# A change to a kernel

A Trainium2 kernel in raw Bass. Each change is traced through the code before it is run; then its result is given, and at the end why.

## The inputs

From the reference program:

~~~python
kernel_name = 'mk_prb_d2_jaxref_r8_a70e6d'
~~~

The reference program's inputs, by name, type and shape:

~~~text
L0_attn_x: float32 [16, 512, 128]
L0_attn_norm_w: float32 [128]
L0_attn_Wq: float32 [128, 128]
L0_attn_Wk: float32 [128, 64]
L0_attn_Wv: float32 [128, 64]
L0_attn_Wo: float32 [128, 128]
L0_attn_gate: float32 []
L0_attn_log_temperature: float32 []
L0_ffn_Wr: float32 [128, 16]
L0_ffn_br: float32 [16]
L0_ffn_W1: float32 [16, 128, 256]
L0_ffn_b1: float32 [16, 256]
L0_ffn_W2: float32 [16, 256, 128]
L0_ffn_b2: float32 [16, 128]
L1_attn_w_q: float32 [128, 128]
L1_attn_w_k: float32 [128, 32]
L1_attn_w_v: float32 [128, 32]
L1_attn_w_o: float32 [128, 128]
L1_attn_g: float32 [128]
L1_ffn_router_w: float32 [8, 128]
L1_ffn_gate_w: float32 [8, 352, 128]
L1_ffn_up_w: float32 [8, 352, 128]
L1_ffn_down_w: float32 [8, 128, 352]
~~~

## The kernel

This version passes the check below. Parts that the changes do not touch are left out, as marked.

~~~python
from contextlib import ExitStack
import numpy as np
import concourse.bass as bass
from concourse import mybir
F32 = mybir.dt.float32
BF16 = mybir.dt.bfloat16
U32 = mybir.dt.uint32
ALU = mybir.AluOpType
ACT = mybir.ActivationFunctionType
AX = mybir.AxisListType.X
P = 128
D = 128
NB, L = 16, 512
T = NB * L
NT = L // P
# ... lines 16 to 22 left out
E1, F1 = 8, 352
FC1 = 3
QKV1 = D + 2 * KV1 * DH1
PRJ1 = QKV1 + E1
GRP = 2 * P
# ... lines 28 to 33 stand in the diff
    def at(self, b):
        self.base, self.n = b * self.per, 0
    def link(self, ins):
        self.n += 1
        ins.then_inc(self.sem, 1)
        self.eng.wait_ge(self.sem, self.base + self.n)
    def link_apart(self, ins):
        self.n += 1
        ins.then_inc(self.sem, 1)
        self.eng.wait_ge(self.sem, self.base + self.n)
        passed(self.eng, self.passed)
    def end(self):
        assert self.n == self.per, (self.sem, self.n, self.per)
def passed(eng, count):
    eng.sem_inc(count, 1)
def allocators(nc, ctx):
    taken = []
    def clear():
        with nc.Block() as block:
            @block.gpsimd
            def _(pool):
                for num in sorted(taken):
                    if num - 1 not in taken:
                        end = next(n for n in range(num, 999) if n not in taken)
                        pool.sem_clear(range(num, end))
    ctx.callback(lambda: clear() if taken else None)
    def sb(name, shape, dt=F32):
        return ctx.enter_context(nc.sbuf_tensor(name, shape, dt))
    def ps(name, shape, dt=F32):
        return ctx.enter_context(nc.psum_tensor(name, shape, dt))
    def sem(name):
        s = ctx.enter_context(nc.semaphore(name))
        taken.append(s.num)
        return s
    return sb, ps, sem
def setup(nc, k, i):
    with ExitStack() as ctx:
        sb, ps, sem = allocators(nc, ctx)
# ... lines 72 to 78 left out
        with nc.Block() as block:
            @block.sync
            def _(sp):
                sp.dma_start(w0[:], i["w0cat"]).then_inc(loaded, 16)
                sp.dma_start(w1[:], i["w1cat"]).then_inc(loaded, 16)
                sp.dma_start(k.wo0[:], i["L0_attn_Wo"]).then_inc(loaded, 16)
                sp.dma_start(k.wo1[:], i["L1_attn_w_o"]).then_inc(loaded, 16)
                sp.dma_start(g0[:], i["norms"]).then_inc(loaded, 16)
                sp.dma_start(k.gate[:], i["gate"]).then_inc(loaded, 16)
                sp.dma_start(k.temp[:], i["logt"]).then_inc(loaded, 16)
                sp.dma_start(k.br0[:], i["br0"]).then_inc(loaded, 16)
                sp.wait_ge(loaded, 8 * 16)
            @block.gpsimd
            def _(pool):
                nc.gpsimd.memset(k.ident_b[:], 0.0)
                nc.gpsimd.memset(k.causal[:], 0.0)
# ... lines 95 to 100 stand in the diff
                                        base=0, pattern=[[-1, P]], channel_multiplier=1).then_inc(pool_made, 1)
                nc.gpsimd.affine_select(out=k.ident_b[:], in_=k.ident_b[:], compare_op=ALU.not_equal, fill=1.0,
                                        base=0, pattern=[[-1, P]], channel_multiplier=1)
                nc.gpsimd.affine_select(out=k.causal[:], in_=k.causal[:], compare_op=ALU.is_ge, fill=-1e30,
                                        base=0, pattern=[[1, P]], channel_multiplier=-1)
                nc.gpsimd.affine_select(out=k.tri[:], in_=k.tri[:], compare_op=ALU.is_gt, fill=0.0,
                                        base=0, pattern=[[1, P]], channel_multiplier=-1).then_inc(pool_made, 1)
                nc.gpsimd.memset(k.ones_b[:], 1.0)
                nc.gpsimd.memset(k.ones_f[:], 1.0)
                nc.gpsimd.memset(k.zeros[:], 0.0).then_inc(pool_made, 1)
            @block.scalar
            def _(act):
                act.wait_ge(loaded, 8 * 16)
                nc.scalar.activation(k.temp[:, 1:2], k.temp[:, 0:1], ACT.Exp).then_inc(act_made, 1)
            @block.vector
            def _(dve):
                dve.wait_ge(loaded, 8 * 16)
                nc.vector.tensor_scalar(k.w0[:, 0:QKV0], w0[:, 0:QKV0], g0[:, 0:1], None, ALU.mult)
                nc.vector.tensor_scalar(k.w1[:, 0:QKV1], w1[:, 0:QKV1], g0[:, 1:2], None, ALU.mult)
# ... lines 120 to 125 stand in the diff
                nc.vector.tensor_scalar(k.run1[:], k.iota[:, 0:E1], float(REG), None, ALU.mult)
                dve.wait_ge(act_made, 1)
                nc.vector.tensor_scalar(k.temp[:, 2:3], k.temp[:, 1:2], -1.0, 80.0, ALU.mult, ALU.add).then_inc(dve_made, 1)
                dve.wait_ge(dve_made, 2)
                nc.vector.tensor_scalar(k.temp[:, 3:4], k.temp[:, 2:3], 0.0, None, ALU.min)
def batch(i, o):
    return 2 * i + o, i + o // 2, o % 2
# ... lines 133 to 143 left out
def layer0_attention(nc, k, x_d, base_d, meta_d, xs_d):
    with ExitStack() as ctx:
        sb, ps, sem = allocators(nc, ctx)
        x = sb("a_x", [P, 2, NT, D])
        xn = sb("a_xn", [P, 2, NT, D])
        xs = sb("a_xs", [P, 2, NT, D])
# ... lines 150 to 169 left out
        bs = sb("a_bs", [P, 2, NT, D])
# ... lines 171 to 182 left out
        meta = sb("a_meta", [P, 2, 4 * NT], U32)
# ... lines 184 to 196 left out
        scattered = k.scattered0
        meta_out = [sem(f"a_meta_out{p}") for p in range(2)]
# ... lines 199 to 201 left out
        dve_ln, dve_qkv, dve_main, pool_ln, pool_fac = (sem(f"a_{n}") for n in ("dve_ln", "dve_qkv", "dve_main", "pool_ln", "pool_fac"))
        with nc.Block() as block:
            @block.vector
            def _(dve):
                nc.vector.memset(kz[:], 0.0).then_inc(x_used, 2)
                nc.vector.memset(ss[:], 0.0)
                nc.vector.memset(mv[:], 0.0).then_inc(exp_done, 2)
                nc.vector.memset(stats[:], 0.0).then_inc(pv_tile, 2 * NT)
                nc.vector.memset(rs[:], 0.0).then_inc(wo_used, 2)
        with nc.Block() as block:
            @block.sync
            def _(sp):
                def load(i, o):
                    b, h, p = batch(i, o)
                    sp.wait_ge(x_used, b + 1)
                    passed(sp, k.passed_sp)
                    sp.dma_start(x[:, p], x_d[bass.ds(b * L, L), :].rearrange("(t p) d -> p t d", p=P)).then_inc(x_in[p], 16)
# ... lines 219 to 223 left out
                def store_base(i, o):
                    b, h, p = batch(i, o)
                    sp.wait_ge(wo_used, b + 3)
                    passed(sp, k.passed_sp)
                    sp.dma_start(base_d[bass.ds(b * L, L), :].rearrange("(t p) d -> p t d", p=P), bs[:, p]).then_inc(base_out[p], 16)
                def body(i, o):
                    prev, nxt, nxt2, nxt3 = flags(i, o)
# ... lines 231 to 245 left out
            def _(dve):
# ... lines 247 to 392 left out
            def _(pool):
# ... lines 394 to 436 left out
                def body(i, o):
                    prev, nxt, nxt2, nxt3 = flags(i, o)
# ... lines 439 to 453 left out
            def _(act):
# ... lines 455 to 490 left out
                def body(i, o):
                    prev, nxt, nxt2, nxt3 = flags(i, o)
# ... lines 493 to 521 left out
            def _(pe):
# ... lines 523 to 592 left out
                def body(i, o):
                    prev, nxt, nxt2, nxt3 = flags(i, o)
# ... lines 595 to 632 left out
                output(0, NB - 1)
PRO_DVE_A = 11
# ... lines 635 to 642 stand in the diff
        self.causal = sb("causal", [P, P], BF16)
        self.tri = sb("tri", [P, P], BF16)
# ... lines 645 to 650 stand in the diff
        self.w0 = sb("w0", [P, PRJ0])
# ... lines 652 to 657 left out
        self.run0 = sb("run0", [P, E0])
# ... lines 659 to 665 stand in the diff
        sb, ps, sem = allocators(nc, ctx)
        chain, fill_ready, zero_out = sem(name + "_chain"), sem(name + "_fill"), sem(name + "_zero")
        fill = sb(name + "_fill", [P, n_exp], U32)
        cnt = sb(name + "_cnt", [P, n_exp])
# ... lines 670 to 673 left out
        before = sb(name + "_before", [P, n_exp])
# ... lines 675 to 679 left out
        live = sb(name + "_live", [P, n_grp])
        with nc.Block() as block:
            def zero_tails(eng, experts):
                eng.wait_ge(fill_ready, 1)
# ... lines 684 to 696 stand in the diff
                c = Chain(dve, chain, 0)
                c.at(0)
                nc.vector.tensor_copy(fill[:], run[:]).then_inc(fill_ready, 1)
# ... lines 700 to 715 left out
                c.link(nc.vector.tensor_reduce(experts[:], begun[:], AX, ALU.add))
                c.link(nc.vector.tensor_reduce(moved[:, 0], move[:], AX, ALU.add))
                nc.vector.tensor_scalar(k.table[:, 0:n_grp, 1], experts[:], float(P), -float(P), ALU.mult, ALU.add)
# ... lines 719 to 731 stand in the diff
        x = sb(name + "_x", [P, NBUF, GT, D])
        w = sb(name + "_w", [P, NBUF, wcols])
        xT = sb(name + "_xT", [P, 2, GRP])
        g = sb(name + "_g", [P, 2, GRP])
        h = sb(name + "_h", [P, 2, chunks, GRP])
        y = sb(name + "_y", [P, NBUF, GT, D])
# ... lines 738 to 751 stand in the diff
            def _(sp):
                def load(j, i, q):
                    row = sp.value_load(k.table[0:1, bass.ds(j, 1), 0], min_val=0, max_val=rows)
# ... lines 755 to 782 stand in the diff
                    j = NBUF * i + q
                    if not (final and q >= NBUF - 2):
                        rows_of(j + 2, i + (q + 2) // NBUF, (q + 2) % NBUF)
                    if not (final and q >= NBUF - 1):
                        up(j + 1, i + (q + 1) // NBUF, (q + 1) % NBUF)
                    down(j, i, q)
                rows_of(0, 0, 0)
                rows_of(1, 0, 1)
                up(0, 0, 0)
                for q in range(NBUF):
                    turn(0, q)
                with eng.Fori(1, last) as i:
                    for q in range(NBUF):
# ... lines 796 to 801 stand in the diff
                    pe.wait_ge(x_in[q], 16 * (i + 1))
                    if not isinstance(j, int) or j >= 2:
                        pe.wait_ge(xT_sb, j - 1)
                    for t in range(GT):
                        last = nc.tensor.transpose(ps_x[q % 2][:, t * P:(t + 1) * P], x[:, q, t, :], k.ident[:])
                    last.then_inc(xT_ps, 1)
                def up(j, i, q):
# ... lines 809 to 818 left out
                def down(j, i, q):
                    pe.wait_ge(h_sb, chunks * (j + 1))
                    if not isinstance(j, int) or j >= 2:
                        pe.wait_ge(y_sb, j - 1)
# ... lines 823 to 827 left out
                    last.then_inc(y_ps, 1)
# ... lines 829 to 836 stand in the diff
                    for c in range(chunks):
# ... lines 838 to 847 left out
                def load_weights(j, q):
                    row = act.value_load(k.table[0:1, bass.ds(j, 1), 1], min_val=0, max_val=(n_exp - 1) * P)
# ... lines 850 to 856 stand in the diff
                    static = isinstance(i, int)
                    if static and i == 0 and q == 0:
                        return
# ... lines 860 to 869 stand in the diff
                    dve.wait_ge(xT_ps, j + 1)
                    if not isinstance(j, int) or j >= 2:
                        dve.wait_ge(h_ps, chunks * (j - 1))
                    nc.vector.tensor_copy(xT[:, q % 2, :], ps_x[q % 2][:, 0:GRP]).then_inc(xT_sb, 1)
                def up(j, i, q):
                    if not gated:
                        return
                    if not isinstance(j, int) or j >= 2:
                        dve.wait_ge(y_ps, j - 1)
                    for c in range(chunks):
                        u = (q * chunks + c) % 4
                        dve.wait_ge(g_sb, chunks * j + c + 1)
# ... lines 882 to 891 stand in the diff
                        nc.vector.tensor_tensor(y[:, q], src, b2, ALU.add).then_inc(y_sb, 1)
                pipeline(dve, rows_of, up, down)
TERMS = 9
SROW = TERMS * DH1
# ... lines 896 to 902 stand in the diff
        xb = sb("c_xb", [P, 2, NT, D])
        mt = sb("c_mt", [P, 2, 4 * NT], U32)
        gy = sb("c_gy", [P, 2, 2 * NT, D])
# ... lines 906 to 916 left out
        rf = sb("c_rf", [P, NT, DH1])
# ... lines 918 to 936 left out
        rcp = sb("c_rcp", [P, NT, HL])
# ... lines 938 to 944 stand in the diff
        oh = sb("c_oh", [P, NT, E1])
        ohb = sb("c_ohb", [P, NT, E1], BF16)
        pos = sb("c_pos", [P, NT, E1])
        ohp = sb("c_ohp", [P, NT, E1])
        slotf = sb("c_slotf", [P, NT])
        sl = sb("c_sl", [P, 2, NT], U32)
        ps_mx = [ps(f"c_ps_mx{n}", [P, L]) for n in range(2)]
        ps_e = ps("c_ps_e", [P, 2, 2, L])
        ps_v = ps("c_ps_v", [P, L])
# ... lines 954 to 963 stand in the diff
            "kT_ps", "kT_sb", "kr_r", "km_r", "kl_r", "kb_r", "qT_ps", "qT_sb", "qr_r", "qm_r", "ql_r")
        (mx_ps, mx_done, mt_ps, sh_ready, s_ps, exp_done, pv, ov_sb, ot_ps, ot_sb, sT_ps, sT_sb, wo_ps, wo_sb,
# ... lines 966 to 973 stand in the diff
                def load(i, o):
                    b, h, p = batch(i, o)
                    if not (isinstance(b, int) and b < 2):
                        sp.wait_ge(comb_done, b - 1)
                        passed(sp, k.passed_sp)
                    sp.dma_start(xb[:, p], base_d[bass.ds(b * L, L), :].rearrange("(t p) d -> p t d", p=P)).then_inc(base_in[p], 16)
                    sp.dma_start(mt[:, p], meta_d[bass.ds(b * P, P), :]).then_inc(meta_in[p], 16)
                def k_stack(i, o):
# ... lines 982 to 991 left out
                    for dst in (kmx, kex):
                        for a in range(3):
                            sp.dma_start(dst[3 * DH1 * a:3 * DH1 * (a + 1), p], kb[:]).then_inc(k_in[p], 16)
                def q_stack(i, o):
# ... lines 996 to 998 left out
                    for t in range(TERMS):
                        sp.dma_start(qst[DH1 * t:DH1 * (t + 1), p], qp[:, t // 3, :]).then_inc(q_in[p], 16)
                def shift(i, o, g):
                    b, h, p = batch(i, o)
                    sp.wait_ge(sh_ready, 4 * b + g + 1)
                    passed(sp, k.passed_sp)
# ... lines 1005 to 1020 stand in the diff
                    if nxt:
                        k_stack(i, o + 1)
# ... lines 1023 to 1033 stand in the diff
                load(0, 0)
                load(0, 1)
                sp.dma_start(rf[:], rf_d.rearrange("(t p) d -> p t d", p=P)).then_inc(const_in, 16)
                sp.wait_ge(made, 3)
                sp.dma_start(kex[SROW:SROW + 2], ones2[:]).then_inc(const_in, 16)
# ... lines 1039 to 1051 stand in the diff
                    b, h, p = batch(i, o)
                    pool.wait_ge(meta_in[p], 16 * (h + 1))
                    if not (isinstance(b, int) and b < 2):
                        pool.wait_ge(comb_done, b - 1)
                    passed(pool, k.passed_pool)
                    for n in range(2 * NT):
                        nc.gpsimd.indirect_dma_start(
                            gy[:, p, n, :], None, ys_d,
                            bass.IndirectOffsetOnAxis(ap=mt[:, p, n:n + 1], axis=0)).then_inc(gathered[p], 16)
                def combine(ln, i, o):
                    b, h, p = batch(i, o)
                    ln.at(b)
                    pool.wait_ge(gathered[p], 16 * 2 * NT * (h + 1))
                    pool.wait_ge(base_in[p], 16 * (h + 1))
# ... lines 1066 to 1070 left out
                    nc.gpsimd.tensor_tensor(x1[:, p], gsum[:], xb[:, p], ALU.add).then_inc(comb_done, 1)
                def norms(ln, i, o):
# ... lines 1073 to 1084 left out
                    nc.gpsimd.tensor_tensor(tmp4[:, 1], r2[:, p], r2[:, p], ALU.mult).then_inc(rstd_ready, 1)
# ... lines 1086 to 1099 left out
                def v_rows(i, o):
                    b, h, p = batch(i, o)
                    pool.wait_ge(prj_sb, NT * (b + 1))
                    pool.wait_ge(pv, 16 * (b - 1) + 2 if not (isinstance(b, int) and b < 1) else 2)
# ... lines 1104 to 1106 left out
                def parts(i, o):
# ... lines 1108 to 1110 left out
                    nc.gpsimd.tensor_tensor(kr[:], k32[:], kh[:], ALU.subtract).then_inc(kr_ready, 1)
                    pool.wait_ge(qT_sb, b + 1)
                    pool.wait_ge(qm_ready, b)
                    nc.gpsimd.tensor_tensor(qr[:], q32[:], qp[:, 0, :], ALU.subtract).then_inc(qr_ready, 1)
                    pool.wait_ge(km_ready, b + 1)
                    pool.wait_ge(kb_ready, b)
                    nc.gpsimd.tensor_tensor(kl[:], kr[:], km[:], ALU.subtract).then_inc(kl_ready, 1)
                    pool.wait_ge(qm_ready, b + 1)
                    nc.gpsimd.tensor_tensor(qp[:, 2, :], qr[:], qp[:, 1, :], ALU.subtract).then_inc(ql_ready, 1)
                def residual(i, o):
# ... lines 1121 to 1123 left out
                    pool.wait_ge(wo_sb, b)
                    nc.gpsimd.tensor_tensor(sx[:], sall[:], xr[:, p], ALU.add).then_inc(sx_ready, 1)
                def scatter(i, o):
                    b, h, p = batch(i, o)
                    pool.wait_ge(slot_ready, b + 1)
                    passed(pool, k.passed_pool)
                    for t in range(NT):
# ... lines 1131 to 1136 stand in the diff
                    if nxt:
                        parts(i, o + 1)
                        v_rows(i, o + 1)
                    if prev:
# ... lines 1141 to 1146 stand in the diff
                    if nxt3:
                        gather(i, o + 3)
                    if nxt2:
                        rotate(i, o + 2)
                gather(0, 0)
                nc.gpsimd.memset(kex[:], 0.0).then_inc(made, 1)
                nc.gpsimd.memset(qk[:], 0.0).then_inc(pv, 2)
                nc.gpsimd.memset(vp[:], 0.0).then_inc(vp_made, 1)
                combine(ln, 0, 0)
                norms(ln, 0, 0)
                pool.wait_ge(vp_made, 1)
                nc.gpsimd.memset(vp[:, :, :, :, DH1:DH1 + 1], 1.0).then_inc(vp_made, 1)
                pool.wait_ge(const_in, 32)
                pool.wait_ge(vp_made, 2)
# ... lines 1161 to 1166 left out
                scatter(0, 0)
                gather(0, 2)
# ... lines 1169 to 1176 stand in the diff
                    b, h, p = batch(i, o)
                    gs = 16 * b + s
# ... lines 1179 to 1188 left out
                def xT_copy(i, o):
# ... lines 1190 to 1192 left out
                    nc.scalar.activation(xnT[:], ps_j[:], ACT.Copy).then_inc(xT_sb, 1)
# ... lines 1194 to 1210 left out
                def qT_copy(i, o):
                    b, h, p = batch(i, o)
                    _, hq, pq = batch(i, o + 1)
# ... lines 1214 to 1224 left out
                def body(i, o):
                    prev, nxt, nxt2, nxt3 = flags(i, o)
# ... lines 1227 to 1255 left out
            def _(dve):
# ... lines 1257 to 1263 left out
                def shifts(i, o, g):
                    b, h, p = batch(i, o)
                    dve.wait_ge(mt_ps, 4 * b + g + 1)
                    if not (isinstance(b, int) and 4 * b + g < 2):
                        dve.wait_ge(sh_in[g % 2], 32 * (2 * b + g // 2))
                    src = ps_j[0:NT * HL, 0:P]
                    nc.vector.tensor_scalar(shb[:, g % 2, 0, :], src, -1.0, None, ALU.mult).then_inc(dve_sh, 1)
                    dve.wait_ge(dve_sh, 4 * b + g + 1)
                    nc.vector.scalar_tensor_tensor(shb[:, g % 2, 1, :], src, -1.0, shb[:, g % 2, 0, :],
                                                   ALU.mult, ALU.subtract).then_inc(sh_ready, 1)
                def normalise(i, o, g):
                    b, h, p = batch(i, o)
                    dve.wait_ge(ot_ps, 4 * b + g + 1)
                    src = ps_j[:].rearrange("p (t h c) -> p t h c", t=NT, h=HL)
# ... lines 1278 to 1280 left out
                    nc.vector.reciprocal(rcp[:], src[:, :, :, DH1]).then_inc(dve_ot, 1)
                    dve.wait_ge(dve_ot, 4 * b + g + 1)
                    nc.vector.tensor_tensor(sall[:, :, 32 * g:32 * (g + 1)].rearrange("p t (h d) -> p t h d", h=HL),
                                            src[:, :, :, 0:DH1], rcp[:].unsqueeze(3).to_broadcast([P, NT, HL, DH1]),
                                            ALU.mult).then_inc(ot_sb, 1)
                def output(i, o):
# ... lines 1287 to 1295 stand in the diff
                        dve.wait_ge(sx_ready, b - 1)
                    dve.wait_ge(comb_done, b + 1)
# ... lines 1298 to 1303 left out
                def k_join(i, o):
                    b, h, p = batch(i, o)
                    _, hq, pq = batch(i, o + 1)
                    if not (isinstance(b, int) and b < 1):
                        dve.wait_ge(k_in[pq], 16 * 6 * hq)
# ... lines 1309 to 1337 left out
                def slots(i, o):
# ... lines 1339 to 1346 left out
                    dve.wait_ge(rank_used, b + 1)
# ... lines 1348 to 1354 stand in the diff
                def statistics(i, o):
                    b, h, p = batch(i, o)
                    ln.at(b)
# ... lines 1358 to 1366 left out
                def normal_rows(i, o):
                    b, h, p = batch(i, o)
                    dve.wait_ge(rstd_ready, b + 1)
                    dve.wait_ge(scattered[p], 16 * NT * h)
# ... lines 1371 to 1380 left out
                def body(i, o):
                    prev, nxt, nxt2, nxt3 = flags(i, o)
# ... lines 1383 to 1435 left out
            def _(pe):
# ... lines 1437 to 1542 left out
                def body(i, o):
                    prev, nxt, nxt2, nxt3 = flags(i, o)
# ... lines 1545 to 1601 left out
                values(0, NB - 1, 15)
# ... lines 1603 to 1661 stand in the diff
    base = dram("base", [T, D])
# ... lines 1663 to 1682 stand in the diff
    ang = (np.arange(L, dtype=np.float32)[:, None] * theta[None, :]).astype(np.float32)
    sign = np.where(np.arange(L) % 2 == 1, -1.0, 1.0).astype(np.float32)
    return (np.cos(ang) + sign[:, None] * np.sin(ang)).astype(np.float32)
def laid_out(a):
# ... lines 1687 to 1692 left out
    down = np.zeros((E1, FC1 * P, D), a["L1_ffn_down_w"].dtype)
# ... lines 1694 to 1715 left out
def kernel(**inputs):
    import concourse.bacc as bacc
    from concourse.bass_utils import run_bass_kernel_spmd
    nc = bacc.Bacc("TRN2", target_bir_lowering=False, num_devices=1)
    arrays = {f"in_{n}": v for n, v in laid_out({n: np.asarray(v) for n, v in inputs.items()}).items()}
    aps = {n[3:]: nc.dram_tensor(n, v.shape, mybir.dt.from_np(v.dtype), kind="ExternalInput").ap() for n, v in arrays.items()}
    out = nc.dram_tensor("out", (T, D), F32, kind="ExternalOutput").ap()
    build(nc, aps, out)
    r = run_bass_kernel_spmd(nc, [arrays], core_ids=[0])
    return r.results[0]["out"].reshape(NB, L, D)
~~~

## The check

Each version is built for the chip and then run in the instruction-level simulator with its race detector on. The run must end, and the outputs must be finite and agree with the reference within bounds. A version can fail by a data race, a semaphore race, a deadlock, NaN or inf, wrong values, a read of memory that it has not written, or a refusal by the build. The simulator fills memory that was never written with NaN and refuses most reads of bytes that still belong to an earlier tile. The race detector takes semaphore waits and drains, with what follows from them, as order. Queue order serves between TensorE's matmuls and transposes, except in the row-tile case below; on another engine it does not order a compute instruction's write after an earlier compute instruction's read, whatever the distance. It also counts as data races, when nothing orders them, two engines on one PSUM bank and 32-partition quadrant, reads included; two matmuls from different row tiles of one tiling mode into one bank and quadrant; and two Pool instructions in which different Q7 cores both read or both write the same 16 partitions, the cores being counted from each operand's start partition. A wait on an engine's compute instruction covers its earlier compute instructions. Most reads of SBUF or PSUM bytes last written under another tensor's name are refused, padding included.

## Change 1, to the kernel above

~~~diff
--- before.py
+++ after.py
@@ -28,6 +28,7 @@
 REG = T + GRP
 NG0 = 2 * T // GRP + E0
 NG1 = T // GRP + E1
+NBUF = 8
 class Chain:
     def __init__(self, eng, sem, per, passed_count=None):
         self.eng, self.sem, self.per, self.passed = eng, sem, per, passed_count
@@ -95,6 +96,9 @@
                 nc.gpsimd.memset(k.ident[:], 0.0).then_inc(pool_made, 1)
                 nc.gpsimd.memset(k.tri[:], 1.0).then_inc(pool_made, 1)
                 nc.gpsimd.memset(k.mhalf[:], -0.5)
+                nc.gpsimd.memset(k.pads[:], 0.0)
+                nc.gpsimd.iota(k.pad_ids[:], pattern=[[1, GRP // P]], base=T, channel_multiplier=GRP // P)
+                nc.gpsimd.iota(k.token_i[:], pattern=[[P, NT]], base=0, channel_multiplier=1)
                 nc.gpsimd.iota(k.iota_i[:], pattern=[[1, 128]], base=0, channel_multiplier=0).then_inc(pool_made, 1)
                 pool.wait_ge(pool_made, 3)
                 nc.gpsimd.affine_select(out=k.ident[:], in_=k.ident[:], compare_op=ALU.not_equal, fill=1.0,
@@ -120,6 +124,8 @@
                 nc.vector.tensor_copy(k.w0[:, QKV0:PRJ0], w0[:, QKV0:PRJ0])
                 nc.vector.tensor_copy(k.w1[:, QKV1:PRJ1], w1[:, QKV1:PRJ1])
                 dve.wait_ge(pool_made, 3)
+                nc.vector.tensor_copy(k.pads[:, :, D].bitcast(mybir.dt.int32), k.pad_ids[:])
+                nc.vector.tensor_copy(k.token[:], k.token_i[:])
                 nc.vector.tensor_copy(k.iota[:], k.iota_i[:]).then_inc(dve_made, 1)
                 dve.wait_ge(dve_made, 1)
                 nc.vector.tensor_scalar(k.run0[:], k.iota[:, 0:E0], float(REG), None, ALU.mult)
@@ -635,8 +641,9 @@
 class Kept:
     def __init__(self, nc, ctx):
         sb, _, sem = allocators(nc, ctx)
-        self.scattered0, self.gathered1, self.scattered1 = ([sem(f"{n}{p}") for p in range(2)] for n in ("scat0_", "gath1_", "scat1_"))
-        self.gathered2 = [sem(f"gath2_{q}") for q in range(4)]
+        self.scattered0, self.gathered1, self.scattered1, self.based = (
+            [sem(f"{n}{p}") for p in range(2)] for n in ("scat0_", "gath1_", "scat1_", "based_"))
+        self.put = [sem(f"put{q}") for q in range(NBUF)]
         self.passed_dve, self.passed_pool, self.passed_sp = (sem(f"passed_{e}") for e in ("dve", "pool", "sp"))
         self.ident = sb("ident", [P, P])
         self.ident_b = sb("ident_b", [P, P], BF16)
@@ -645,6 +652,10 @@
         self.ones_b = sb("ones_b", [P, P], BF16)
         self.ones_f = sb("ones_f", [P, DH0])
         self.zeros = sb("zeros", [P, GRP // P * D])
+        self.pads = sb("pads", [P, GRP // P, D + 1])
+        self.pad_ids = sb("pad_ids", [P, GRP // P], mybir.dt.int32)
+        self.token_i = sb("token_i", [P, NT], mybir.dt.int32)
+        self.token = sb("token", [P, NT])
         self.mhalf = sb("mhalf", [P, 32])
         self.iota_i = sb("iota_i", [P, 128], mybir.dt.int32)
         self.iota = sb("iota", [P, 128])
@@ -659,7 +670,7 @@
         self.step = sb("step", [P, E0])
         self.run1 = sb("run1", [P, E1])
         self.table = sb("table", [P, max(NG0, NG1), 2], mybir.dt.int32)
-def group_table(nc, k, run, n_exp, n_grp, xs_d, name):
+def group_table(nc, k, run, n_exp, n_grp, xs_d, name, base_d=None):
     spare = n_exp * REG
     steps = T // GRP
     with ExitStack() as ctx:
@@ -684,13 +695,19 @@
                 for e in experts:
                     row = eng.value_load(fill[0:1, e:e + 1], min_val=0, max_val=n_exp * REG - GRP)
                     eng.dma_start(xs_d[bass.ds(row, GRP), :].rearrange("(p t) d -> p (t d)", p=P), k.zeros[:]).then_inc(zero_out, 16)
+                    if base_d is not None:
+                        eng.dma_start(base_d[bass.ds(row, GRP), :].rearrange("(p t) d -> p (t d)", p=P),
+                                      k.pads[:].rearrange("p t d -> p (t d)")).then_inc(zero_out, 16)
             @block.sync
             def _(sp):
                 zero_tails(sp, range(0, n_exp, 2))
-                sp.wait_ge(zero_out, 16 * (n_exp + 1))
+                sp.wait_ge(zero_out, 16 * (n_exp + 1) * (1 if base_d is None else 2))
             @block.scalar
             def _(act):
                 act.dma_start(xs_d[spare:spare + GRP, :].rearrange("(p t) d -> p (t d)", p=P), k.zeros[:]).then_inc(zero_out, 16)
+                if base_d is not None:
+                    act.dma_start(base_d[spare:spare + GRP, :].rearrange("(p t) d -> p (t d)", p=P),
+                                  k.pads[:].rearrange("p t d -> p (t d)")).then_inc(zero_out, 16)
                 zero_tails(act, range(1, n_exp, 2))
             @block.vector
             def _(dve):
@@ -719,13 +736,13 @@
                 c.link(nc.vector.scalar_tensor_tensor(moved[:, 1], k.iota[:, 0:n_grp], float(GRP), moved[:, 0], ALU.mult, ALU.add))
                 c.link(nc.vector.scalar_tensor_tensor(moved[:, 2], moved[:, 1], -float(spare), live[:], ALU.add, ALU.mult))
                 nc.vector.tensor_scalar(k.table[:, 0:n_grp, 0], moved[:, 2], float(spare), None, ALU.add)
-def expert_ffn(nc, k, layer, xs_d, ys_d, w_d, meta_d, n_slots, name):
+def expert_ffn(nc, k, layer, xs_d, ys_d, w_d, name, meta_d=None, base_d=None):
     gated = layer == 1
     n_exp, n_grp, chunks = (E1, NG1, FC1) if gated else (E0, NG0, F0 // P)
     wup = (2 if gated else 1) * chunks * P
     wcols = w_d.shape[1]
     GT = GRP // P
-    NBUF = 8
+    n_slots = 2 * NT
     rows = n_exp * REG
     with ExitStack() as ctx:
         sb, ps, sem = allocators(nc, ctx)
@@ -738,14 +755,19 @@
         ps_x = [ps(f"{name}_ps_x{n}", [P, 512]) for n in range(2)]
         ps_h = [ps(f"{name}_ps_h{n}", [P, 2, GRP]) for n in range(4)]
         ps_y = [ps(f"{name}_ps_y{n}", [P, 512]) for n in range(2)]
-        meta = sb(name + "_meta", [P, NB, meta_d.shape[1]], U32)
-        slot = sb(name + "_slot", [P, NB, n_slots])
-        down_by = sb(name + "_down_by", [P, 2, NB, n_slots])
-        total = sb(name + "_total", [P, 2, NB, n_slots])
+        if gated:
+            base = sb(name + "_base", [P, NBUF, GT, D + 1])
+            base_in = [sem(f"{name}_base_in{n}") for n in range(NBUF)]
+        else:
+            meta = sb(name + "_meta", [P, NB, 4 * NT], U32)
+            slot = sb(name + "_slot", [P, NB, n_slots])
+            down_by = sb(name + "_down_by", [P, 2, NB, n_slots])
+            total = sb(name + "_total", [P, 2, NB, n_slots])
         meta_in, meta_new, meta_out, pool_chain = (sem(f"{name}_{n}") for n in ("meta_in", "meta_new", "meta_out", "pool_chain"))
         x_in = [sem(f"{name}_x_in{n}") for n in range(NBUF)]
         w_in = [sem(f"{name}_w_in{n}") for n in range(NBUF)]
-        y_out = [sem(f"{name}_y_out{n}") for n in range(NBUF)]
+        y_out = k.put if gated else [sem(f"{name}_y_out{n}") for n in range(NBUF)]
+        y_dmas = 16 * GT if gated else 16
         xT_ps, xT_sb, h_ps, g_sb, h_sb, y_ps, y_sb = (sem(f"{name}_{n}") for n in ("xT_ps", "xT_sb", "h_ps", "g_sb", "h_sb", "y_ps", "y_sb"))
         with nc.Block() as block:
             @block.sync
@@ -755,28 +777,21 @@
                     if not (isinstance(i, int) and i == 0):
                         sp.wait_ge(y_sb, j - NBUF + 1)
                     sp.dma_start(x[:, q], xs_d[bass.ds(row, GRP), :].rearrange("(t p) d -> p t d", p=P)).then_inc(x_in[q], 16)
+                    if gated:
+                        if not (isinstance(i, int) and i == 0):
+                            sp.wait_ge(y_out[q], y_dmas * i)
+                        sp.dma_start(base[:, q], base_d[bass.ds(row, GRP), :].rearrange("(t p) d -> p t d", p=P)).then_inc(base_in[q], 16)
                 for q in range(NBUF):
                     load(q, 0, q)
-                sp.dma_start(meta[:], meta_d.rearrange("(b p) c -> p b c", p=P)).then_inc(meta_in, 16)
+                if not gated:
+                    sp.dma_start(meta[:], meta_d.rearrange("(b p) c -> p b c", p=P)).then_inc(meta_in, 16)
                 with sp.Fori(1, n_grp // NBUF) as i:
                     for q in range(NBUF):
                         load(NBUF * i + q, i, q)
-                sp.wait_ge(meta_new, 1)
-                sp.dma_start(meta_d.rearrange("(b p) c -> p b c", p=P), meta[:]).then_inc(meta_out, 16)
-                sp.wait_ge(meta_out, 16)
-            @block.gpsimd
-            def _(pool):
-                c = Chain(pool, pool_chain, 0)
-                c.at(0)
-                pool.wait_ge(meta_in, 16)
-                nc.gpsimd.memset(total[:, 1], 0.0)
-                c.link(nc.gpsimd.tensor_copy(slot[:], meta[:, :, 0:n_slots]))
-                for e in range(n_exp):
-                    c.link(nc.gpsimd.tensor_scalar(down_by[:, e % 2], slot[:], float(e * REG), k.step[:, e:e + 1],
-                                                   ALU.is_ge, ALU.mult))
-                    c.link(nc.gpsimd.tensor_tensor(total[:, e % 2], total[:, 1 - e % 2], down_by[:, e % 2], ALU.add))
-                c.link(nc.gpsimd.tensor_tensor(down_by[:, 0], slot[:], total[:, (n_exp - 1) % 2], ALU.subtract))
-                nc.gpsimd.tensor_copy(meta[:, :, 0:n_slots], down_by[:, 0]).then_inc(meta_new, 1)
+                if not gated:
+                    sp.wait_ge(meta_new, 1)
+                    sp.dma_start(meta_d.rearrange("(b p) c -> p b c", p=P), meta[:]).then_inc(meta_out, 16)
+                    sp.wait_ge(meta_out, 16)
             def pipeline(eng, rows_of, up, down):
                 last = n_grp // NBUF - 1
                 def turn(i, q, final=False):
@@ -796,6 +811,35 @@
                         turn(i, q)
                 for q in range(NBUF):
                     turn(last, q, True)
+            def nothing(j, i, q):
+                pass
+            @block.gpsimd
+            def _(pool):
+                def put_rows(j, i, q):
+                    pool.wait_ge(y_sb, j + 1)
+                    passed(pool, k.passed_pool)
+                    for t in range(GT):
+                        nc.gpsimd.indirect_dma_start(
+                            ys_d, bass.IndirectOffsetOnAxis(ap=base[:, q, t, D:D + 1].bitcast(U32), axis=0),
+                            y[:, q, t, :], None, bounds_check=T - 1, oob_is_err=False).then_inc(y_out[q], 16)
+                def move_slots():
+                    c = Chain(pool, pool_chain, 0)
+                    c.at(0)
+                    pool.wait_ge(meta_in, 16)
+                    nc.gpsimd.memset(total[:, 1], 0.0)
+                    c.link(nc.gpsimd.tensor_copy(slot[:], meta[:, :, 0:n_slots]))
+                    for e in range(n_exp):
+                        c.link(nc.gpsimd.tensor_scalar(down_by[:, e % 2], slot[:], float(e * REG), k.step[:, e:e + 1],
+                                                       ALU.is_ge, ALU.mult))
+                        c.link(nc.gpsimd.tensor_tensor(total[:, e % 2], total[:, 1 - e % 2], down_by[:, e % 2], ALU.add))
+                    c.link(nc.gpsimd.tensor_tensor(down_by[:, 0], slot[:], total[:, (n_exp - 1) % 2], ALU.subtract))
+                    nc.gpsimd.tensor_copy(meta[:, :, 0:n_slots], down_by[:, 0]).then_inc(meta_new, 1)
+                if gated:
+                    pipeline(pool, nothing, nothing, put_rows)
+                    for q in range(NBUF):
+                        pool.wait_ge(y_out[q], y_dmas * (n_grp // NBUF))
+                else:
+                    move_slots()
             @block.tensor
             def _(pe):
                 def rows_of(j, i, q):
@@ -829,8 +873,6 @@
                 pipeline(pe, rows_of, up, down)
             @block.scalar
             def _(act):
-                def rows_of(j, i, q):
-                    pass
                 def up(j, i, q):
                     if not isinstance(j, int) or j >= 2:
                         act.wait_ge(y_ps, j - 1)
@@ -850,7 +892,8 @@
                     act.dma_start(w[:, q], w_d[bass.ds(row, P), :]).then_inc(w_in[q], 16)
                 def store(j, q, more):
                     act.wait_ge(y_sb, j + 1)
-                    act.dma_start(ys_d[bass.ds(j * GRP, GRP), :].rearrange("(t p) d -> p t d", p=P), y[:, q]).then_inc(y_out[q], 16)
+                    if not gated:
+                        act.dma_start(ys_d[bass.ds(j * GRP, GRP), :].rearrange("(t p) d -> p t d", p=P), y[:, q]).then_inc(y_out[q], 16)
                     if more:
                         load_weights(j + NBUF, q)
                 def down(j, i, q):
@@ -860,10 +903,11 @@
                     store(j - 1, (q - 1) % NBUF, not (static and i == n_grp // NBUF - 1 and q > 0))
                 for q in range(NBUF):
                     load_weights(q, q)
-                pipeline(act, rows_of, up, down)
+                pipeline(act, nothing, up, down)
                 store(n_grp - 1, NBUF - 1, False)
-                for q in range(NBUF):
-                    act.wait_ge(y_out[q], 16 * (n_grp // NBUF))
+                if not gated:
+                    for q in range(NBUF):
+                        act.wait_ge(y_out[q], y_dmas * (n_grp // NBUF))
             @block.vector
             def _(dve):
                 def rows_of(j, i, q):
@@ -882,10 +926,11 @@
                         nc.vector.tensor_tensor(h[:, q % 2, c, :], ps_h[u][:, 1, :], g[:, u % 2, :], ALU.mult).then_inc(h_sb, 1)
                 def down(j, i, q):
                     dve.wait_ge(y_ps, j + 1)
-                    dve.wait_ge(y_out[q], 16 * i)
+                    dve.wait_ge(y_out[q], y_dmas * i)
                     src = ps_y[q % 2][:, 0:GRP].rearrange("p (t d) -> p t d", t=GT)
                     if gated:
-                        nc.vector.tensor_copy(y[:, q], src).then_inc(y_sb, 1)
+                        dve.wait_ge(base_in[q], 16 * (i + 1))
+                        nc.vector.tensor_tensor(y[:, q], src, base[:, q, :, 0:D], ALU.add).then_inc(y_sb, 1)
                     else:
                         b2 = w[:, q, wcols - D:wcols].unsqueeze(1).to_broadcast([P, GT, D])
                         dve.wait_ge(w_in[q], 16 * (i + 1))
@@ -896,7 +941,7 @@
 KROWS = 96
 QSCALE = float(D) ** -0.5
 PRO_DVE_C, LN_DVE_C, LN_POOL_C = 9, 1, 8
-def layer1_attention(nc, k, ys_d, base_d, meta_d, rf_d, base2_d, meta2_d, xs2_d):
+def layer1_attention(nc, k, ys_d, base_d, meta_d, rf_d, base2_d, xs2_d):
     HL = KV1
     with ExitStack() as ctx:
         sb, ps, sem = allocators(nc, ctx)
@@ -938,7 +983,7 @@
         sall = sb("c_sall", [P, NT, D])
         sT = sb("c_sT", [P, L])
         sx = sb("c_sx", [P, NT, D])
-        bs = sb("c_bs", [P, 2, NT, D])
+        bs = sb("c_bs", [P, 2, NT, D + 1])
         mx8 = sb("c_mx8", [P, NT, 8])
         ix8 = sb("c_ix8", [P, NT, 8], U32)
         ixf = sb("c_ixf", [P, NT])
@@ -954,10 +999,10 @@
         ps_j = ps("c_ps_j", [P, L])
         def sems(*names):
             return [sem("c_" + n) for n in names]
-        gathered, scattered = k.gathered1, k.scattered1
-        base_in, meta_in, k_in, q_in, sh_in, base2_out, meta2_out = (
+        gathered, scattered, based = k.gathered1, k.scattered1, k.based
+        base_in, meta_in, k_in, q_in, sh_in = (
             [sem(f"c_{n}{p}") for p in range(2)]
-            for n in ("base_in", "meta_in", "k_in", "q_in", "sh_in", "base2_out", "meta2_out"))
+            for n in ("base_in", "meta_in", "k_in", "q_in", "sh_in"))
         (comb_done, stats_ready, rstd_ready, xn_ready, xr_ready, xT_ps, xT_sb, proj_ps, prj_sb, qk_ready, v_ready,
          kT_ps, kT_sb, kr_ready, km_ready, kl_ready, kb_ready, qT_ps, qT_sb, qr_ready, qm_ready, ql_ready) = sems(
             "comb", "stats_r", "rstd_r", "xn_r", "xr_r", "xT_ps", "xT_sb", "proj", "prj_sb", "qk_r", "v_r",
@@ -966,8 +1011,8 @@
          sx_ready, oh_ready, rank_ps, rank_used, slot_ready, const_in) = sems(
             "mx_ps", "mx_done", "mt_ps", "sh_r", "s_ps", "exp", "pv", "ov_sb", "ot_ps", "ot_sb", "sT_ps", "sT_sb",
             "wo_ps", "wo_sb", "sx_r", "oh_r", "rank_ps", "rank_u", "slot_r", "const")
-        dve_pro, dve_ln, dve_sh, dve_ot, pool_ln, made, vp_made = sems(
-            "dve_pro", "dve_ln", "dve_sh", "dve_ot", "pool_ln", "made", "vp_made")
+        dve_pro, dve_ln, dve_sh, dve_ot, pool_ln, made, vp_made, next_tokens = sems(
+            "dve_pro", "dve_ln", "dve_sh", "dve_ot", "pool_ln", "made", "vp_made", "next_tokens")
         with nc.Block() as block:
             @block.sync
             def _(sp):
@@ -1005,16 +1050,6 @@
                     for n in range(2):
                         sp.dma_start(qst[SROW + n:SROW + n + 1, p, HL * g:HL * (g + 1), :],
                                      shb[:, g % 2, n, :]).then_inc(sh_in[g % 2], 16)
-                def store_slots(i, o):
-                    b, h, p = batch(i, o)
-                    sp.wait_ge(slot_ready, b + 1)
-                    passed(sp, k.passed_sp)
-                    sp.dma_start(meta2_d[bass.ds(b * P, P), :], sl[:, p]).then_inc(meta2_out[p], 16)
-                def store_base(i, o):
-                    b, h, p = batch(i, o)
-                    sp.wait_ge(wo_sb, b + 1)
-                    passed(sp, k.passed_sp)
-                    sp.dma_start(base2_d[bass.ds(b * L, L), :].rearrange("(t p) d -> p t d", p=P), bs[:, p]).then_inc(base2_out[p], 16)
                 def body(i, o):
                     prev, nxt, nxt2, nxt3 = flags(i, o)
                     shift(i, o, 1)
@@ -1023,11 +1058,7 @@
                         q_stack(i, o + 1)
                     if nxt3:
                         load(i, o + 3)
-                    if prev:
-                        store_base(i, o - 1)
                     shift(i, o, 2)
-                    if nxt:
-                        store_slots(i, o + 1)
                     shift(i, o, 3)
                     if nxt:
                         shift(i, o + 1, 0)
@@ -1039,13 +1070,8 @@
                 load(0, 2)
                 k_stack(0, 0)
                 q_stack(0, 0)
-                store_slots(0, 0)
                 shift(0, 0, 0)
                 bodies(sp, body)
-                store_base(0, NB - 1)
-                for p in range(2):
-                    sp.wait_ge(base2_out[p], 16 * (NB // 2))
-                    sp.wait_ge(meta2_out[p], 16 * (NB // 2))
             @block.gpsimd
             def _(pool):
                 def gather(i, o):
@@ -1131,6 +1157,14 @@
                         nc.gpsimd.indirect_dma_start(
                             xs2_d, bass.IndirectOffsetOnAxis(ap=sl[:, p, t:t + 1], axis=0),
                             xn[:, p, t, :], None).then_inc(scattered[p], 16)
+                def scatter_base(i, o):
+                    b, h, p = batch(i, o)
+                    pool.wait_ge(wo_sb, b + 1)
+                    passed(pool, k.passed_pool)
+                    for t in range(NT):
+                        nc.gpsimd.indirect_dma_start(
+                            base2_d, bass.IndirectOffsetOnAxis(ap=sl[:, p, t:t + 1], axis=0),
+                            bs[:, p, t, :], None).then_inc(based[p], 16)
                 ln = Chain(pool, pool_ln, LN_POOL_C, k.passed_pool)
                 def body(i, o):
                     prev, nxt, nxt2, nxt3 = flags(i, o)
@@ -1141,6 +1175,9 @@
                         residual(i, o - 1)
                     if nxt2:
                         combine(ln, i, o + 2)
+                    if prev:
+                        scatter_base(i, o - 1)
+                    if nxt2:
                         norms(ln, i, o + 2)
                     if nxt:
                         scatter(i, o + 1)
@@ -1169,8 +1206,10 @@
                 rotate(0, 1)
                 bodies(pool, body)
                 residual(0, NB - 1)
+                scatter_base(0, NB - 1)
                 for p in range(2):
                     pool.wait_ge(scattered[p], 16 * NT * (NB // 2))
+                    pool.wait_ge(based[p], 16 * NT * (NB // 2))
             @block.scalar
             def _(act):
                 def exps(i, o, s, half):
@@ -1287,9 +1326,12 @@
                     b, h, p = batch(i, o)
                     dve.wait_ge(wo_ps, b + 1)
                     dve.wait_ge(sx_ready, b + 1)
-                    dve.wait_ge(base2_out[p], 16 * h)
-                    nc.vector.tensor_tensor(bs[:, p].rearrange("p t d -> p (t d)"), ps_j[:],
-                                            sx[:].rearrange("p t d -> p (t d)"), ALU.add).then_inc(wo_sb, 1)
+                    dve.wait_ge(based[p], 16 * NT * h)
+                    dve.wait_ge(next_tokens, b)
+                    nc.vector.tensor_copy(bs[:, p, :, D].bitcast(U32), k.token[:])
+                    nc.vector.tensor_scalar(k.token[:], k.token[:], float(L), None, ALU.add).then_inc(next_tokens, 1)
+                    nc.vector.tensor_tensor(bs[:, p, :, 0:D], ps_j[:].rearrange("p (t d) -> p t d", t=NT), sx[:],
+                                            ALU.add).then_inc(wo_sb, 1)
                 def keep_x1(i, o):
                     b, h, p = batch(i, o)
                     if not (isinstance(b, int) and b < 2):
@@ -1348,7 +1390,7 @@
                     pro.link(nc.vector.tensor_tensor(ohp[:], oh[:], pos[:], ALU.mult))
                     pro.link(nc.vector.tensor_reduce(slotf[:], ohp[:], AX, ALU.add))
                     dve.wait_ge(scattered[p], 16 * NT * h)
-                    dve.wait_ge(meta2_out[p], 16 * h)
+                    dve.wait_ge(based[p], 16 * NT * h)
                     nc.vector.tensor_copy(sl[:, p], slotf[:]).then_inc(slot_ready, 1)
                     pro.end()
                 ln = Chain(dve, dve_ln, LN_DVE_C, k.passed_dve)
@@ -1603,59 +1645,6 @@
                 free = token_rows((ot_sb, 4 * NB - 1), 0, NB - 1, 3)
                 free = s_rows(free, 0, NB - 1)
                 s_project(free, 0, NB - 1)
-def output_rows(nc, k, ys2_d, base2_d, meta2_d, out_d):
-    NBUF = 4
-    with ExitStack() as ctx:
-        sb, ps, sem = allocators(nc, ctx)
-        xb = sb("o_xb", [P, NBUF, NT, D])
-        sl = sb("o_sl", [P, NBUF, NT], U32)
-        gy = sb("o_gy", [P, NBUF, NT, D])
-        ob = sb("o_ob", [P, NBUF, NT, D])
-        gathered = k.gathered2
-        base_in, slot_in, stored = ([sem(f"o_{n}{q}") for q in range(NBUF)] for n in ("base_in", "slot_in", "stored"))
-        added = sem("o_added")
-        with nc.Block() as block:
-            @block.sync
-            def _(sp):
-                def load(b, i, q):
-                    if not isinstance(i, int):
-                        sp.wait_ge(added, b - NBUF + 1)
-                        passed(sp, k.passed_sp)
-                    sp.dma_start(sl[:, q], meta2_d[bass.ds(b * P, P), :]).then_inc(slot_in[q], 16)
-                    sp.dma_start(xb[:, q], base2_d[bass.ds(b * L, L), :].rearrange("(t p) d -> p t d", p=P)).then_inc(base_in[q], 16)
-                for q in range(NBUF):
-                    load(q, 0, q)
-                with sp.Fori(1, NB // NBUF) as i:
-                    for q in range(NBUF):
-                        load(NBUF * i + q, i, q)
-            @block.gpsimd
-            def _(pool):
-                with pool.Fori(0, NB // NBUF) as i:
-                    for q in range(NBUF):
-                        pool.wait_ge(slot_in[q], 16 * (i + 1))
-                        pool.wait_ge(added, NBUF * i)
-                        passed(pool, k.passed_pool)
-                        for t in range(NT):
-                            nc.gpsimd.indirect_dma_start(
-                                gy[:, q, t, :], None, ys2_d,
-                                bass.IndirectOffsetOnAxis(ap=sl[:, q, t:t + 1], axis=0)).then_inc(gathered[q], 16)
-            @block.vector
-            def _(dve):
-                with dve.Fori(0, NB // NBUF) as i:
-                    for q in range(NBUF):
-                        dve.wait_ge(base_in[q], 16 * (i + 1))
-                        dve.wait_ge(gathered[q], 16 * NT * (i + 1))
-                        dve.wait_ge(stored[q], 16 * i)
-                        nc.vector.tensor_tensor(ob[:, q], gy[:, q], xb[:, q], ALU.add).then_inc(added, 1)
-            @block.scalar
-            def _(act):
-                with act.Fori(0, NB // NBUF) as i:
-                    for q in range(NBUF):
-                        b = NBUF * i + q
-                        act.wait_ge(added, b + 1)
-                        act.dma_start(out_d[bass.ds(b * L, L), :].rearrange("(t p) d -> p t d", p=P), ob[:, q]).then_inc(stored[q], 16)
-                for q in range(NBUF):
-                    act.wait_ge(stored[q], 16 * (NB // NBUF))
 def build(nc, i, out):
     def dram(name, shape, dt=F32):
         return nc.dram_tensor(name, shape, dt, kind="Internal").ap()
@@ -1663,20 +1652,17 @@
     meta = dram("meta", [NB * P, 4 * NT], U32)
     xs = dram("xs", [E0 * REG + GRP, D])
     ys = dram("ys", [NG0 * GRP, D])
-    base2 = dram("base2", [T, D])
-    meta2 = dram("meta2", [NB * P, NT], U32)
+    base2 = dram("base2", [E1 * REG + GRP, D + 1])
     xs2 = dram("xs2", [E1 * REG + GRP, D])
-    ys2 = dram("ys2", [NG1 * GRP, D])
     with ExitStack() as ctx:
         k = Kept(nc, ctx)
         setup(nc, k, i)
         layer0_attention(nc, k, i["x"], base, meta, xs)
         group_table(nc, k, k.run0, E0, NG0, xs, "gt0")
-        expert_ffn(nc, k, 0, xs, ys, i["we0"], meta, 2 * NT, "f0")
-        layer1_attention(nc, k, ys, base, meta, i["rf"], base2, meta2, xs2)
-        group_table(nc, k, k.run1, E1, NG1, xs2, "gt1")
-        expert_ffn(nc, k, 1, xs2, ys2, i["we1"], meta2, NT, "f1")
-        output_rows(nc, k, ys2, base2, meta2, out)
+        expert_ffn(nc, k, 0, xs, ys, i["we0"], "f0", meta_d=meta)
+        layer1_attention(nc, k, ys, base, meta, i["rf"], base2, xs2)
+        group_table(nc, k, k.run1, E1, NG1, xs2, "gt1", base2)
+        expert_ffn(nc, k, 1, xs2, out, i["we1"], "f1", base_d=base2)
 def rotary_factors():
     d = np.arange(DH1)
     theta = np.power(np.float32(10000.0), (-2.0 * (d // 2) / DH1).astype(np.float32)).astype(np.float32)
~~~

### Trace

1. Hunks in order.
 - `NBUF = 8` becomes a module constant.
 - `setup` gains `k.pads`, `k.pad_ids`, `k.token_i` and `k.token`.
 - `Kept` gains semaphores `based` (2) and `put` (8), drops `gathered2`, and allocates the four new tensors.
 - `group_table` also fills the tails of `base_d` with `k.pads`.
 - `expert_ffn` for layer 1 loads `base` [P, 8, 2, D+1], adds it on the Vector engine, and scatters `y` from Pool straight to `out` by token number. The slot moving stays for layer 0 only.
 - `layer1_attention` widens `bs` to D+1 columns, drops `store_slots` and `store_base`, and adds `scatter_base`, `next_tokens` and the token column.
 - `slots` waits on `based` in place of `meta2_out`.
 - `output_rows`, `meta2` and `ys2` go, and `base2` grows to E1*REG+GRP rows.

2. Setup. Are the new bytes written before they are read? Pool does `memset(k.pads[:], 0.0)` and two `iota` calls, then `iota(k.iota_i…).then_inc(pool_made, 1)`, the third increment. A wait on a compute instruction covers the earlier compute instructions of that engine, so `dve.wait_ge(pool_made, 3)` orders both new copies. The pads column D is written after the memset, under the same name. `token` becomes p + 128t for t = 0..3, which matches the `(t p)` layout. The block ends before other blocks read these tensors.

3. Pad ids: `base=T, channel_multiplier=2, pattern=[[1, 2]]` gives 8192 + 2p + t, from 8192 to 8447. All lie above `bounds_check=T - 1`, so with `oob_is_err=False` pad rows are dropped. Real tokens run from 0 to 8191, each once. No repeated destination appears.

4. `group_table` with `base_d`. The increments of `zero_out` are 9 fills of xs2 and 9 of base2, 16 each. The wait is `16 * (n_exp + 1) * 2` = 288. The counts agree. `k.pads` is [P, 2, 129] and flattens to 258 elements, while 256 rows of 129 viewed as `(p t) d` give 258 per partition. The shapes match. Rows scattered in attention are ordered by its final `pool.wait_ge(based[p], 16 * NT * (NB // 2))` = 512, where 8 batches of 4 DMAs of 16 make 512.

5. `expert_ffn`, layer 1. NG1 = 8192/256 + 8 = 40, so there are 5 rounds of 8. At i = 0 the loads wait for nothing, and `dve.wait_ge(y_out[q], y_dmas * i)` is 0. At j = 0, `base_in[0]` reaches 16, Vector writes `y[:, 0]`, `y_sb` becomes 1, and Pool's `wait_ge(y_sb, 1)` passes, so its two scatters bring `put[0]` to 32. At i = 1, q = 0 the load of `base` waits for `put[0]` = 32, so both the Vector read and the offset read of `base` are finished. At i = 4 the waits are 128, and the end waits for 32*5 = 160. Both scatters that share one semaphore are always counted in full.

6. Could that pipeline deadlock? Sync waits on `y_sb` at j-7 and on `put[q]` from the previous round. Pool waits only on `y_sb`. One buffer's output in the previous round never needs the same buffer's load in the next round. ACT's `store` only waits for `y_sb` and loads weights when gated. No cycle appears in these lines.

7. `scatter_base`. Pool waits `wo_sb, b + 1`, then reads `sl[:, p]` and `bs[:, p]`. `sl` of that parity is rewritten by `slots` of batch b+2, which waits `based[p]` at 16*NT*h. For b = 2, h = 1, this is 64, the four DMAs of batch 0. The rewrite is ordered. Whether Vector reaches `output(i, o-1)` before `slots(i, o+1)` lies in lines left out (1383 to 1435); if it did not, Pool and Vector would wait on each other. The printed lines do not decide it.

8. `output`, reads and writes of `bs`. For b = 2 the wait `dve.wait_ge(based[p], 64)` orders the overwrite after the scatters of batch 0. The copy writes column D and the add writes columns 0 to D-1, so the two touch different bytes. `wo_sb` on the later add covers the earlier copy as well. The PSUM input is one only, `ps_j`, which is legal.

9. `output`, the token state. The lines are `dve.wait_ge(next_tokens, b)`, then `tensor_copy(bs[:, p, :, D].bitcast(U32), k.token[:])`, then `tensor_scalar(k.token[:], k.token[:], float(L), None, ALU.add).then_inc(next_tokens, 1)`.
 At b = 0 the wait is for 0 and the copy reads `k.token`. At b = 1 the wait is for 1, so the write of batch 0 is complete before the read: read after write is closed. At b = 15 it is for 15, and the same holds. Values run p + 128t + 512b, up to 8191, exact in fp32.

10. What about the write after the read inside one batch? At b = 0 the copy reads 4 columns of `k.token` in every partition, and the next Vector instruction overwrites those same columns. The copy carries no increment, and no wait or drain stands between the two. `next_tokens` is raised by the writer, after the write; the wait before the copy concerns the previous batch. The add that raises `wo_sb` comes later still. Both are Vector instructions, and under the check's rule queue order on that engine does not order a write after an earlier read.
 The Trainium skill's Vector page describes a start-to-start gap after each op but says it is not a data-visibility fence, so it supplies no wait either. The pair is therefore unordered at the first call of `output`, for every batch, on every schedule.

11. Can something else supply the order? The input and output of the `tensor_scalar` are its own in-place operand, which is a single instruction and no matter. No other engine's semaphore is consumed between the two lines. The suspicion stands.

12. Remaining places. `k.token` has no other reader. Removing `store_slots` and `store_base` takes with them the waits on `meta2_out` and `base2_out`; both are replaced by `based`. In SBUF, `base` takes 8256 bytes per partition in the layer-1 FFN and `bs` grows by 32 in attention, beside the four new tensors in `Kept`, while the meta tensors leave the former; a total cannot be formed. The operands of the new `iota`, strided copy and scatter show no rule broken.

13. Weighing. The values would come out right, and the pipelined scatter holds in its counts. The unseen Vector body order is a possible hang only. The certain fault is the unsignalled read of `k.token` followed by its overwrite on the Vector engine, met in the first `output`. The forecast is a data race on `k.token`.

Verdict before the run: it fails with a data race (chance of passing: 8 in 100).

### Result

The version passed the check.

## Why change 1 passed

A near version failed with a data race:

~~~text
RaceCondition: Single-core race (core 0)
WRITE(out) without proper synchronization with prior op WRITE(out) that updates put3 to 16, but this WRITE only waited on put3 >= 0. Both are SDMA packets (numbered per (queue, engine) ring, over the whole run, in the order their producers registered them): prior is packet #390 on SWDGE queue 0 (qPoolDynamic) engine 11; current is packet #399 on SWDGE queue 0 (qPoolDynamic) engine 0: different SDMA engines of one queue, and nothing but a waited semaphore orders packets across engines. Remedy: wait the earlier DMA's semaphore before issuing the later one, or keep every packet of one destination [cut]
[cut]
~~~

From that version to this one:

~~~diff
--- before.py
+++ after.py
@@ -822,5 +822,5 @@
                         nc.gpsimd.indirect_dma_start(
                             ys_d, bass.IndirectOffsetOnAxis(ap=base[:, q, t, D:D + 1].bitcast(U32), axis=0),
-                            y[:, q, t, :], None).then_inc(y_out[q], 16)
+                            y[:, q, t, :], None, bounds_check=T - 1, oob_is_err=False).then_inc(y_out[q], 16)
                 def move_slots():
                     c = Chain(pool, pool_chain, 0)
@@ -1706,6 +1706,6 @@
     arrays = {f"in_{n}": v for n, v in laid_out({n: np.asarray(v) for n, v in inputs.items()}).items()}
     aps = {n[3:]: nc.dram_tensor(n, v.shape, mybir.dt.from_np(v.dtype), kind="ExternalInput").ap() for n, v in arrays.items()}
-    out = nc.dram_tensor("out", (T + GRP, D), F32, kind="ExternalOutput").ap()
+    out = nc.dram_tensor("out", (T, D), F32, kind="ExternalOutput").ap()
     build(nc, aps, out)
     r = run_bass_kernel_spmd(nc, [arrays], core_ids=[0])
-    return r.results[0]["out"][:T].reshape(NB, L, D)
+    return r.results[0]["out"].reshape(NB, L, D)
~~~

The riskiest place is the direct scatter into `out`. Every expert's tail, and the spare group, is filled from the same `k.pads`, whose column D holds ids 8192 to 8447. Those ids are distinct inside one 256-row window but repeat from group to group, and `put_rows` itself waits only on `y_sb`, which follows `put[q]` of the same buffer's earlier rounds but not the `put` of the groups just before it in the other buffers.

The line that keeps this right is `bounds_check=T - 1, oob_is_err=False`: every pad id exceeds 8191, so no pad row is written. The real tokens 0 to 8191 each go out once, so the remaining writes have disjoint destinations and need no order.

The near version had no bounds check and gave `out` `T + GRP` rows, so pad rows landed. Its message names two writes of `out`, the prior one raising `put3` to 16, the later one having waited only for `put3 >= 0`, on different SDMA engines. The message does not print the colliding rows, but real ids occur once and pad ids are distinct inside a window, so they can only be pad rows of two groups. The deciding rule is in the message, that only a waited semaphore orders packets across engines, and the Trainium skill's DMA page agrees.

Buffer reuse is kept by `sp.wait_ge(y_out[q], y_dmas * i)` and `dve.wait_ge(y_out[q], y_dmas * i)`, 32 per round.

On a chip. No chip run of this version is shown, and a pass in the simulator leaves that open.

The trace in hindsight. Steps 10, 11 and 13 went wrong. They took the copy from `k.token[:]`, followed by `tensor_scalar(k.token[:], k.token[:], float(L), None, ALU.add)`, as a certain race on every schedule. The run reported none, although the stated check says queue order does not order such a pair, and the result does not say why.

Step 11 dismissed the fact that the `tensor_scalar` also reads `k.token`, at the same addresses and after the copy on one engine. That is a likely reason, not a proven one. Step 10 also leaned on a warning in the Vector page that concerns a read after a write. For a write after a read, the page's statement that the next op does not normally start until the pipe empties points towards safety, with its exception for ops that are not held.

Step 3 quoted the right line, but did not say that pad ids repeat between groups, so that giving `out` more rows in its place would not do. The sums in steps 4 and 5 recount correctly, and so do the figures for `base` and `bs` in step 12. Step 7's possible hang did not occur.

To carry over. When a scatter by stored index replaces a gather, list the destinations of padding rows across all groups, and check that duplicates are dropped or ordered by a waited semaphore.
